# A change to a kernel

A Trainium2 kernel in raw Bass. Each change is traced through the code before it is run; then its result is given, and at the end why.

## The inputs

From the reference program:

~~~python
kernel_name = 'mk_seq_postln_d1_jaxref_r4_1dbf8a'
~~~

The reference program's inputs, by name, type and shape:

~~~text
L0_attn_x: float32 [2, 2048, 256]
L0_attn_norm1_scale: float32 [256]
L0_attn_norm2_scale: float32 [256]
L0_attn_Wq: float32 [256, 256]
L0_attn_bq: float32 [256]
L0_attn_Wk: float32 [256, 256]
L0_attn_bk: float32 [256]
L0_attn_Wv: float32 [256, 256]
L0_attn_bv: float32 [256]
L0_attn_Wg: float32 [256, 256]
L0_attn_bg: float32 [256]
L0_attn_Wo: float32 [256, 256]
L0_attn_bo: float32 [256]
L0_attn_router_W: float32 [256, 8]
L0_attn_router_b: float32 [8]
L0_attn_W1: float32 [8, 256, 1024]
L0_attn_b1: float32 [8, 1024]
L0_attn_W2: float32 [8, 1024, 256]
L0_attn_b2: float32 [8, 256]
L0_ffn_ln_gamma: float32 [256]
L0_ffn_ln_beta: float32 [256]
L0_ffn_router_w: float32 [8, 256]
L0_ffn_w12: float32 [8, 2048, 256]
L0_ffn_w3: float32 [8, 256, 1024]
~~~

## The kernel

This version passes the check below. Parts that the changes do not touch are left out, as marked.

~~~python
from contextlib import ExitStack
import numpy as np
import concourse.bass as bass
from concourse import mybir
F32 = mybir.dt.float32
F32R = mybir.dt.float32r
BF16 = mybir.dt.bfloat16
I32 = mybir.dt.int32
ALU = mybir.AluOpType
ACT = mybir.ActivationFunctionType
AX_X = mybir.AxisListType.X
P = 128
BATCH, SEQ, D = 2, 2048, 256
N = BATCH * SEQ
NT = N // P
TPB = NT // BATCH
KD = D // P
H, DK = 16, 16
HALF = DK // 2
CHUNK = 64
E = 8
HPH = P // DK
SW = P + HPH
HID = 1024
NF = HID // P
CAP = 1280
SLOTS = E * CAP
TILES_E = CAP // P
UW = 256
UPE = CAP // UW
UNITS = E * UPE
UT = UW // P
# ... lines 33 to 43 stand in the diff
C_TOK = C_REV + E
C_DUMP = C_TOK + 2 * NT
C_SEG = C_DUMP + SC
C_META = C_SEG + E * NT
C_EPS = C_META + 6
C_N = C_EPS + 2
CT = 8
CHUNKS = NT // CT
ACT_SHARE = (5, 4)
def by_act(c, T):
    return T % CT < ACT_SHARE[c]
def shape_constants():
# ... lines 56 to 63 left out
    token = r[:, None] * NT + np.arange(NT)[None, :] + 1
    for choice in range(2):
        share = [0.5 if by_act(choice, T) else 1.0 for T in range(NT)]
        c[:, C_TOK + choice * NT:C_TOK + (choice + 1) * NT] = token * np.array(share)[None, :]
# ... lines 68 to 71 left out
    half = np.arange(HALF, dtype=np.float32) / np.float32(HALF)
# ... lines 73 to 77 left out
def by_partition(dram):
    return dram[0:N].rearrange("(p t) d -> p t d", t=NT)
def after(eng, sem, count, passed=None):
    if isinstance(count, int) and count <= 0:
        return
    eng.wait_ge(sem, count)
    if passed is not None:
        eng.sem_inc(passed, 1)
# ... lines 86 to 97 left out
def add_plain(nc, pool, io, X, kept, g):
    t = slice(g * 8, (g + 1) * 8)
    for b in range(2):
        pool.wait_ge(kept[f"x1{b}"], 16 * (g + 1) * 4)
    nc.gpsimd.dma_start(by_partition(io["acc1"])[:, t, :], X[:, t, :], accum_op=ALU.add).then_inc(kept["plus"], 16)
def attention_phase(nc, bank, io, X, xn, x1, kept, LGA, cst, small, wraw, ws0):
    used = []
    with ExitStack() as ctx:
        def sb(name, shape, dt=F32):
            return ctx.enter_context(nc.sbuf_tensor("A_" + name, shape, dt))
        def sem(name):
            used.append(nc.alloc_semaphore(name="A_" + name))
            return used[-1]
# ... lines 111 to 122 left out
        mhalf = sb("mhalf", [P, 4])
        less1 = sb("less1", [P, 1])
        warm = sb("warm", [P, 1])
# ... lines 126 to 149 left out
        s_wh, s_wl, s_wrs, s_bob, s_cst, s_vz0, s_half, s_wt, s_wte, s_wx, s_wxe = map(
            sem, ("wh", "wl", "wrs", "bob", "cst", "vz0", "half", "wt", "wte", "wx", "wxe"))
        s_ssq1, s_r1, s_tx, s_xT, s_xl = map(sem, ("ssq1", "r1", "tx", "xT", "xl"))
        s_pj0, s_pjv, s_pjg, s_qk, s_ra, s_rb, s_rot = map(sem, ("pj0", "pjv", "pjg", "qk", "ra", "rb", "rot"))
        s_ex, s_phi, s_vf, s_vz, s_gt, s_th, s_lx, s_xbx = map(sem, ("ex", "phi", "vf", "vz", "gt", "th", "lx", "xbx"))
        s_tq, s_qT, s_sa, s_mk, s_num = map(sem, ("tq", "qT", "sa", "mk", "num"))
        s_den, s_rden, s_ng, s_og = map(sem, ("den", "rden", "ng", "og"))
        s_to, s_oT, s_wo, s_xb, s_x1 = map(sem, ("to", "oT", "wo", "xb", "x1"))
# ... lines 158 to 180 left out
        block = ctx.enter_context(nc.Block(no_gpsimd_drain=True))
# ... lines 182 to 559 left out
        def sb(name, shape, dt=F32):
            return ctx.enter_context(nc.sbuf_tensor(f"{tag}_{name}", shape, dt))
        def sem(name):
            return ctx.enter_context(nc.semaphore(f"{tag}_{name}"))
        self.nc, self.bank, self.io, self.first, self.IDX, self.cst, self.bias = nc, bank, io, first, IDX, cst, bias
        self.LG = LG
# ... lines 566 to 586 left out
        self.row = sb("row", [P, 2, NT, STEPS], F32R)
# ... lines 588 to 597 left out
        nc, cst = self.nc, self.cst
# ... lines 599 to 609 left out
        shape = [P, CT, E, TILES_E]
# ... lines 611 to 619 left out
        nc, cst = self.nc, self.cst
        V = nc.vector
        LG, META, best, eq, oh = self.LG, self.META, self.best, self.eq, self.oh
        lg = LG[:, :, :] if self.first else self.bank[0][:, D:D + NT * E].rearrange("p (t e) -> p t e", e=E)
        revc = cst[:, C_REV:C_REV + E].unsqueeze(1).to_broadcast([P, NT, E])
        done = [0]
# ... lines 626 to 688 left out
        chain(V.scalar_tensor_tensor(out=self.free[:, :], in0=v_ps, scalar=0.0, in1=cst[:, C_DUMP:C_DUMP + SC],
                                     op0=ALU.is_equal, op1=ALU.mult))
        V.scalar_tensor_tensor(out=self.IDX[:, 0:SC], in0=v_ps, scalar=-1.0, in1=self.free[:, :], op0=ALU.add, op1=ALU.add)
    def place(self, pe):
        nc, bank = self.nc, self.bank
# ... lines 694 to 711 left out
def routing_phase(nc, bank, io, X, kept, LG, IDX, cst, small, wrg, fold, used):
    with ExitStack() as ctx:
        R = Routing(nc, bank, ctx, io, "R1", True, LG, IDX, cst, small["rbias"])
# ... lines 715 to 717 left out
        s_one, s_beta, s_fps, s_fold = [ctx.enter_context(nc.semaphore(f"R1_{k}")) for k in ("one", "beta", "fps", "fold")]
        block = ctx.enter_context(nc.Block(no_gpsimd_drain=True))
        @block.sync
        def _(sp):
            R.store(sp)
        @block.gpsimd
        def _(pool):
            nc.gpsimd.memset(ones[:, :], 1.0).then_inc(s_one, 1)
            add_plain(nc, pool, io, X, kept, NT // 8 - 1)
            R.constants(pool)
            nc.clear_and_free_semaphores(used)
        @block.scalar
        def _(act):
            for k in range(KD):
                nc.scalar.activation(wrg[:, k, :], wr2[:, k, :], ACT.Copy, scale=scb[:, k:k + 1]).then_inc(s_beta, 1)
                nc.scalar.activation(beta[:, k, :], cst[:, C_ID:C_ID + P], ACT.Identity, scale=0.0,
                                     bias=scb[:, KD + k:KD + k + 1]).then_inc(s_beta, 1)
            act.wait_ge(s_fps, 1)
            nc.scalar.activation(fold[:, :, :], bank[5][:, 0:2 * E].rearrange("p (a e) -> p a e", a=2), ACT.Copy).then_inc(s_fold, 1)
            R.rows(act)
        @block.vector
        def _(dve):
            R.select(dve)
        @block.tensor
        def _(pe):
            pe.wait_ge(s_beta, 2 * KD)
            pe.wait_ge(s_one, 1)
            for k in range(KD):
                nc.tensor.matmul(bank[5][:, 0:E], beta[:, k, :], wr2[:, k, :], start=(k == 0), stop=(k == KD - 1))
            for k in range(KD):
                ins = nc.tensor.matmul(bank[5][:, E:2 * E], ones[:, :], wrg[:, k, :], start=(k == 0), stop=(k == KD - 1))
            ins.then_inc(s_fps, 1)
            R.place(pe)
def expert_phase(nc, bank, passed, io, tag, glu, X, ysb, s_ys, s_head, kept, IDX, scb, cst, wraw, ws):
    row_dram, acc_dram, meta_dram, w_dram = ((io["acc1"], io["acc2"], io["meta2"], io["w_ffn"]) if glu else
# ... lines 753 to 756 left out
    with ExitStack() as ctx:
        def sb(name, shape, dt=F32):
            return ctx.enter_context(nc.sbuf_tensor(f"{tag}_{name}", shape, dt))
        def sem(name):
            return ctx.enter_context(nc.semaphore(f"{tag}_{name}"))
# ... lines 762 to 765 left out
        gate = sb("gate", [P, SC])
# ... lines 767 to 770 left out
        sg = sb("sg", [P, 4, UW]) if glu else None
        yraw = None if glu else sb("yraw", [P, UT, D])
        warm = sb("warm", [P, 1])
        b1 = None if glu else sb("b1", [P, E * NF])
        b2 = None if glu else sb("b2", [P, E, D])
        s_ld, s_gx, s_gm, s_gp, s_gt, s_tg, s_xr, s_xh, s_xl = map(
            sem, ("ld", "gx", "gm", "gp", "gt", "tg", "xr", "xh", "xl"))
        s_hd, s_sg, s_hh, s_hl = map(sem, ("hd", "sg", "hh", "hl"))
        s_hm, s_xgn = (sem("hm"), sem("xgn")) if glu else (None, None)
        s_y, s_ye, s_yb, s_yf, s_wld, s_wh, s_wl = map(sem, ("y", "ye", "yb", "yf", "wld", "wh", "wl"))
        s_pass_pe, s_pass_sp = passed["pe"], passed["sp"]
        RING = 4
        s_free = s_hm if glu else s_sg
        b_y, b_t = bank[4:6], bank[6]
        t_ps = b_t[:, :].rearrange("p (k n) -> p k n", k=KD)
        ident = cst[:, C_ID:C_ID + P]
        next_w = 0 if glu else 1536
        def experts(eng, unit, at_expert=None):
            def one(e, s, last):
# ... lines 790 to 803 stand in the diff
            if not glu:
                sp.dma_start(b1[:, :], io["b1"]).then_inc(s_ld, 16)
                sp.dma_start(b2[:, :, :].rearrange("p e d -> p (e d)"), io["b2"].partition_broadcast(P)).then_inc(s_ld, 16)
            sp.wait_ge(s_tg, 1)
            def next_weights(e, s, last):
                if not last:
                    after(sp, s_wl, e * 4 + 4, s_pass_sp)
                    sp.dma_start(wraw[:, 0:4 * qw], w_dram[bass.ds(e + 1, 1)].rearrange("a p n -> p (a n)")).then_inc(s_wld, 16)
                elif not glu:
                    sp.wait_ge(s_wl, e * 4 + 4)
                    sp.dma_start(wraw[:, :], io["w_ffn"][0]).then_inc(s_wld, 16)
            with sp.Fori(0, E // 2 - 1) as ee:
                for s in range(2):
# ... lines 817 to 826 stand in the diff
                return bass.IndirectOffsetOnAxis(ap=IDX[:, u * UT + j:u * UT + j + 1], axis=0)
            def x_rows(u):
                for j in range(UT):
                    nc.gpsimd.indirect_dma_start(out=xg[:, j, :], out_offset=None, in_=row_dram,
                                                 in_offset=at_slots(u, j)).then_inc(s_gx, 16)
            def meta_rows(u):
                for j in range(UT):
                    nc.gpsimd.indirect_dma_start(out=mg[:, j, :], out_offset=None, in_=meta_dram,
                                                 in_offset=at_slots(u, j)).then_inc(s_gm, 16)
            def add_rows(u, each=False):
                for j in range(UT):
                    if each:
                        pool.wait_ge(s_yb, UT * (u + 1) + j + 1)
                    nc.gpsimd.indirect_dma_start(out=acc_dram, out_offset=at_slots(u, j), in_=ysb[:, j, :], in_offset=None,
# ... lines 841 to 846 stand in the diff
            x_rows(0)
            meta_rows(0)
            free_rows(1)
            x_rows(1)
            pool.wait_ge(s_gt, 1)
# ... lines 852 to 858 stand in the diff
                    pool.wait_ge(s_gt, u + 2)
                    meta_rows(u + 2)
                if u > 0:
                    pool.wait_ge(s_ys, 16 * UT * u)
                pool.sem_inc(s_yf, 1)
                if u == UNITS - 1:
                    add_rows(u, each=True)
# ... lines 866 to 871 stand in the diff
                for k in range(KD):
                    nc.scalar.activation(xraw[:, k, :], t_ps[:, k, :], ACT.Identity, scale=scb[:, k:k + 1],
                                         bias=scb[:, KD + k:KD + k + 1]).then_inc(s_xr, 1)
            nc.scalar.activation(warm[:, :], cst[:, C_EPS:C_EPS + 1], ACT.Silu if glu else ACT.Gelu)
            act.sem_inc(s_sg, RING)
            act.sem_inc(s_yb, UT)
            if glu:
                act.sem_inc(s_ye, UT)
            else:
                act.wait_ge(s_ld, 16 * 2)
            def normal_rows(n):
                act.wait_ge(s_gm, n * (16 * UT))
                act.wait_ge(s_gx, n * (16 * UT))
                for j in range(UT):
                    nc.scalar.activation(xgn[:, j, :], xg[:, j, :], ACT.Identity, scale=mg[:, j, 4:5],
                                         bias=mg[:, j, 5:6]).then_inc(s_xgn, 1)
            if glu:
                normal_rows(1)
            act.wait_ge(s_tg, 1)
            raw_rows()
            def unit(e, c, u, s, width, more):
                for f in range(NF):
                    g = u * NF + f
                    if glu and more and f == NF // 2:
                        act.wait_ge(s_tg, u + 1)
                        normal_rows(u + 2)
                    act.wait_ge(s_hd, g + 1)
                    ps = bank[f % RING]
                    if glu:
                        act.wait_ge(s_hm, g + 1)
                        nc.scalar.activation(sg[:, f % RING, :], ps[:, 0:UW], ACT.Silu).then_inc(s_sg, 1)
                    else:
                        act.wait_ge(s_hl, g + 1)
                        nc.scalar.activation(hraw[:, f % RING, :], ps[:, 0:UW], ACT.Gelu,
                                             bias=b1[:, bass.ds(e * NF + f, 1)]).then_inc(s_sg, 1)
                if more:
                    act.wait_ge(s_tg, u + 2)
                    act.wait_ge(s_xl, u + 1)
                    raw_rows()
                if width:
                    act.wait_ge(s_wld, e * 16 + 16)
# ... lines 913 to 926 stand in the diff
                                             scale=gate[:, bass.ds(u * UT + j, 1)]).then_inc(s_ye, 1)
                    act.wait_ge(s_ye, u * UT + 2 * UT)
                    act.sem_inc(s_yb, UT)
                else:
                    for j in range(UT):
                        act.wait_ge(s_ye, u * UT + (UT + j + 1))
                        nc.scalar.activation(ysb[:, j, :], yraw[:, j, :], ACT.Copy,
                                             scale=gate[:, bass.ds(u * UT + j, 1)]).then_inc(s_yb, 1)
            experts(act, unit)
        @block.vector
        def _(dve):
            V = nc.vector
            def split_rows(n):
                dve.wait_ge(s_xr, 2 * n)
                V.tensor_copy(xT[:, 0, :, :], xraw[:, :, :]).then_inc(s_xh, 1)
                dve.wait_ge(s_xh, n)
                V.tensor_tensor(xT[:, 1, :, :], xraw[:, :, :], xT[:, 0, :, :].bitcast(F32), ALU.subtract).then_inc(s_xl, 1)
            def gates(e, n):
                dve.wait_ge(s_gm, n * (16 * UT) + 16 * UT)
                if not isinstance(n, int):
                    dve.wait_ge(s_gt, n)
                V.scalar_tensor_tensor(out=gm[:, :, :], in0=mg[:, :, 0:2], scalar=cst[:, bass.ds(e + C_REV, 1)], in1=mg[:, :, 2:4],
# ... lines 949 to 954 stand in the diff
                dve.sem_inc(s_hm, RING)
            dve.sem_inc(s_wl, 4)
            if not glu:
                dve.sem_inc(s_ye, UT)
                dve.wait_ge(s_ld, 16 * 2)
            split_rows(1)
            def unit(e, c, u, s, width, more):
                def product(f):
                    dve.wait_ge(s_sg, u * NF + f + 1 + RING)
                    dve.wait_ge(s_hl, u * NF + f + 1)
                    V.tensor_tensor(hraw[:, f % RING, :], sg[:, f % RING, :], bank[f % RING][:, UW:2 * UW],
                                    ALU.mult).then_inc(s_hm, 1)
                def high(f):
                    if f == 0:
                        dve.wait_ge(s_y, u + 1)
                    dve.wait_ge(s_hm if glu else s_sg, u * NF + f + 1 + RING)
                    V.tensor_copy(hT[:, 0, f, :], hraw[:, f % RING, :]).then_inc(s_hh, 1)
                def low(f):
                    dve.wait_ge(s_hh, u * NF + f + 1)
                    V.tensor_tensor(hT[:, 1, f, :], hraw[:, f % RING, :], hT[:, 0, f, :].bitcast(F32),
                                    ALU.subtract).then_inc(s_hl, 1)
                lag = 1 if glu else 0
                for f in range(NF + 1 + lag):
                    if glu and f < NF:
                        product(f)
                    if lag <= f < NF + lag:
                        high(f - lag)
                    if f > lag:
                        low(f - 1 - lag)
                if more:
                    split_rows(u + 2)
                if width:
                    dve.wait_ge(s_wh, e * 4 + c + 1)
# ... lines 988 to 994 stand in the diff
                    for j in range(UT):
                        if not more and j > 0:
                            dve.wait_ge(s_y, u + 2 + j)
                        V.tensor_tensor(yraw[:, j, :], b_y[j][:, 0:D], b2[:, bass.ds(e, 1), :].rearrange("p a d -> p (a d)"),
                                        ALU.add).then_inc(s_ye, 1)
            experts(dve, unit)
        @block.tensor
        def _(pe):
            def turn_rows(n):
                pe.wait_ge(s_xgn if glu else s_gx, n * UT if glu else n * 16 * UT)
# ... lines 1005 to 1007 left out
                ins.then_inc(s_tg, 1)
            def product(out, wts, mov, first, last):
# ... lines 1010 to 1013 left out
                return nc.tensor.matmul(out, wl, mh, start=False, stop=last)
            pe.sem_inc(s_y, 1)
            turn_rows(1)
            def unit(e, c, u, s, width, more):
                w = ws[s]
                pe.wait_ge(s_xl, u + 1)
                for f in range(NF):
                    pe.wait_ge(s_free, u * NF + f + 1)
                    for g in range(2 if glu else 1):
                        for k in range(KD):
                            at = k * (2 * HID if glu else HID) + g * HID + f * P
                            ins = product(bank[f % RING][:, g * UW:(g + 1) * UW],
                                          [w[:, a, at:at + P] for a in range(2)],
                                          [xT[:, a, k, :] for a in range(2)], k == 0, k == KD - 1)
                    ins.then_inc(s_hd, 1)
                if more:
                    turn_rows(u + 2)
                pe.wait_ge(s_ye, u * UT + UT)
                def second(f, j):
                    pe.wait_ge(s_hl, u * NF + f + 1 + RING)
                    return product(b_y[j][:, 0:D], [hT[:, a, f, j * P:(j + 1) * P] for a in range(2)],
                                   [w[:, a, w2_at + f * D:w2_at + (f + 1) * D] for a in range(2)], f == 0, f == NF - 1)
                if more:
                    for f in range(NF):
                        for j in range(UT):
                            ins = second(f, j)
                    ins.then_inc(s_y, 1)
                else:
                    for j in range(UT):
                        for f in range(NF):
                            ins = second(f, j)
                        ins.then_inc(s_y, 1)
# ... lines 1046 to 1051 left out
    for _ in range(count):
        nc.tensor.matmul(spare[:, :], w[:, 0, 0:P], w[:, 0, 0:4 * P], start=True, stop=True)
def between_phase(nc, bank, io, X, LG, IDX, cst, wrg, fold, ws0, s_ys, s_head):
    with ExitStack() as ctx:
        def sb(name, shape, dt=F32):
            return ctx.enter_context(nc.sbuf_tensor(f"C1_{name}", shape, dt))
        def sem(name):
            return ctx.enter_context(nc.semaphore(f"C1_{name}"))
        bias = sb("bias", [P, NT, E])
        R = Routing(nc, bank, ctx, io, "R2", False, LG, IDX, cst, bias)
        META = R.META
        st = sb("st", [P, 2, G, 6])
        mv = sb("mv", [P, 2, G, 2])
        sd = sb("sd", [P, 2, G, 2])
        rs = sb("rs", [P, NT])
        nb = sb("nb", [P, NT])
        aT = sb("aT", [P, 2, G, KD, P])
        warm = sb("warm", [P, 1])
        s_ldx = s_head + [sem(f"ldx{g}") for g in range(HEAD, GROUPS)]
        s_bs, s_mv, s_sd, s_rs, s_nb, s_x2, s_tr, s_aT, s_rt = map(sem, ("bs", "mv", "sd", "rs", "nb", "x2", "tr", "aT", "rt"))
        s_sa, s_base = map(sem, ("sa", "base"))
        ident = cst[:, C_ID:C_ID + P]
        eps, eps2 = cst[:, C_EPS:C_EPS + 1], cst[:, C_EPS + 1:C_EPS + 2]
# ... lines 1075 to 1077 left out
        block = ctx.enter_context(nc.Block(no_gpsimd_drain=True))
        @block.sync
        def _(sp):
            sp.wait_ge(s_ys, 16 * UT * UNITS)
            for g in range(HEAD, GROUPS):
                t = slice(g * G, (g + 1) * G)
                sp.dma_start(X[:, t, :], by_partition(io["acc1"])[:, t, :]).then_inc(s_ldx[g], 16)
            for g in range(GROUPS):
                t = slice(g * G, (g + 1) * G)
                sp.wait_ge(s_x2, (g + 1) * G)
                sp.dma_start(by_partition(io["acc2"])[:, t, :], X[:, t, :]).then_inc(s_sa, 16)
            R.store(sp)
            sp.wait_ge(s_sa, 16 * GROUPS)
        @block.gpsimd
        def _(pool):
            R.constants(pool)
            for g in range(GROUPS):
                pool.wait_ge(s_nb, g + 1)
                for r in range(G):
                    n = g * G + r
                    pool.wait_ge(s_tr, n + 1)
                    nc.gpsimd.tensor_scalar(X[:, n, :], X[:, n, :], rs[:, n:n + 1], nb[:, n:n + 1], ALU.mult, ALU.add).then_inc(s_x2, 1)
        @block.scalar
        def _(act):
            nc.scalar.activation(warm[:, :], eps, ACT.Sqrt)
            def roots(g):
                act.wait_ge(s_mv, (g + 1) * G)
                if g >= 2:
                    act.wait_ge(s_rs, 2 * (g - 1))
                nc.scalar.activation(sd[:, g % 2, :, 0], mv[:, g % 2, :, 1], ACT.Sqrt, bias=eps).then_inc(s_sd, 1)
                nc.scalar.activation(sd[:, g % 2, :, 1], mv[:, g % 2, :, 1], ACT.Sqrt, bias=eps2, scale=1.0 + EPS).then_inc(s_sd, 1)
            def evict(g):
                if g >= 2:
                    act.wait_ge(s_rt, (g - 1) * G)
                for r in range(G):
                    act.wait_ge(s_tr, g * G + r + 1)
                    nc.scalar.activation(aT[:, g % 2, r, :, :], turned(g * G + r), ACT.Copy).then_inc(s_aT, 1)
            for g in range(GROUPS):
                evict(g)
                roots(g)
            R.rows(act)
        @block.vector
        def _(dve):
            V = nc.vector
            def moments(g):
                dve.wait_ge(s_ldx[g], 16)
                for r in range(G):
                    V.bn_stats(st[:, g % 2, r, :], X[:, g * G + r, :]).then_inc(s_bs, 1)
                if g >= 1:
                    scales(g - 1)
                if g >= 2:
                    dve.wait_ge(s_sd, 2 * (g - 1))
                for r in range(G):
                    dve.wait_ge(s_bs, g * G + r + 1)
                    V.bn_aggr(mv[:, g % 2, r, :], st[:, g % 2, r, :]).then_inc(s_mv, 1)
            def scales(g):
                t = slice(g * G, (g + 1) * G)
                dve.wait_ge(s_sd, 2 * (g + 1))
                V.reciprocal(rs[:, t], sd[:, g % 2, :, 0]).then_inc(s_rs, 1)
                V.reciprocal(META[:, t, 4], sd[:, g % 2, :, 1]).then_inc(s_rs, 1)
                dve.wait_ge(s_rs, 2 * g + 2)
                dve.wait_ge(s_mv, (g + 1) * G)
                V.scalar_tensor_tensor(out=META[:, t, 5], in0=mv[:, g % 2, :, 0], scalar=-1.0, in1=META[:, t, 4], op0=ALU.mult, op1=ALU.mult)
                V.scalar_tensor_tensor(out=nb[:, t], in0=mv[:, g % 2, :, 0], scalar=-1.0, in1=rs[:, t],
                                       op0=ALU.mult, op1=ALU.mult).then_inc(s_nb, 1)
# ... lines 1143 to 1145 left out
            dve.wait_ge(s_nb, GROUPS)
            V.tensor_tensor(bias[:, :, :], META[:, :, 5].unsqueeze(2).to_broadcast([P, NT, E]),
                            fold[:, 1, :].unsqueeze(1).to_broadcast([P, NT, E]), ALU.mult).then_inc(s_base, 1)
            dve.wait_ge(s_base, 1)
            V.tensor_tensor(bias[:, :, :], bias[:, :, :], fold[:, 0, :].unsqueeze(1).to_broadcast([P, NT, E]), ALU.add).then_inc(s_base, 1)
# ... lines 1151 to 1153 left out
        @block.tensor
        def _(pe):
            def turn(n):
                pe.wait_ge(s_ldx[n // G], 16)
                if n >= 5:
                    pe.wait_ge(s_aT, n - 4)
                for k in range(KD):
                    ins = nc.tensor.transpose(turned(n)[:, k, :], X[:, n, k * P:(k + 1) * P], ident)
                ins.then_inc(s_tr, 1)
            def logits(n):
                pe.wait_ge(s_aT, n + 1)
                for k in range(KD):
                    ins = nc.tensor.matmul(bank[0][:, D + n * E:D + (n + 1) * E], aT[:, n // G % 2, n % G, k, :], wrg[:, k, :],
                                           start=(k == 0), stop=(k == KD - 1))
                ins.then_inc(s_rt, 1)
            for n in range(NT + 3):
                if n < NT:
                    turn(n)
                keep_busy(nc, bank[7], ws0, 1)
# ... lines 1173 to 1261 stand in the diff
            return ctx.enter_context(nc.sbuf_tensor(name, shape, dt))
# ... lines 1263 to 1269 stand in the diff
        wrg, fold = sb("wrg", [P, KD, E]), sb("fold", [P, 2, E])
        kept = {k: ctx.enter_context(nc.semaphore(f"kept_{k}")) for k in ("xn0", "xn1", "x10", "x11", "plus")}
        ysb = sb("ysb", [P, UT, D])
        LG = sb("LG", [P, NT, E])
        IDX = sb("IDX", [P, SC], I32)
        cst = sb("cst", [P, C_N])
        small = {"rbias": sb("rbias", [P, E]), "sc_moe": sb("sc_moe", [P, 2 * KD]), "sc_ffn": sb("sc_ffn", [P, 2 * KD]),
                 "wr2": sb("wr2", [P, KD, E])}
        wraw = sb("wraw", [P, 4 * 1536])
        ws0 = sb("ws0", [P, 2, 6144], F32R)
# ... lines 1280 to 1290 stand in the diff
    g = {k: np.asarray(v) for k, v in inputs.items()}
    def column(v):
        return v.reshape(KD, P).T
    w1 = g["L0_attn_W1"].reshape(E, KD, P, HID).transpose(0, 2, 1, 3).reshape(E, P, -1)
    w2 = g["L0_attn_W2"].reshape(E, NF, P, D).transpose(0, 2, 1, 3).reshape(E, P, -1)
    w12 = g["L0_ffn_w12"].transpose(0, 2, 1).reshape(E, KD, P, 2 * HID).transpose(0, 2, 1, 3).reshape(E, P, -1)
    w3 = g["L0_ffn_w3"].transpose(0, 2, 1).reshape(E, NF, P, D).transpose(0, 2, 1, 3).reshape(E, P, -1)
    consts, rope = shape_constants()
    arrays = {
        "x": g["L0_attn_x"],
        "consts": consts,
        "rope": rope,
        "wqkvg": np.concatenate([g[f"L0_attn_W{c}"] for c in "qkvg"], axis=1),
# ... lines 1304 to 1306 left out
        "cols": np.concatenate([column(g[f"L0_attn_{c}"]) for c in ("norm1_scale", "norm2_scale", "bo")], axis=1),
        "wr1": g["L0_attn_router_W"],
        "rb": g["L0_attn_router_b"],
        "w_moe": np.concatenate([w1, w2], axis=2),
        "b1": g["L0_attn_b1"].reshape(E * NF, P).T,
        "b2": g["L0_attn_b2"].reshape(-1),
        "sc_moe": np.concatenate([column(g["L0_attn_norm2_scale"]), np.zeros((P, KD), np.float32)], axis=1),
        "sc_ffn": np.concatenate([column(g["L0_ffn_ln_gamma"]), column(g["L0_ffn_ln_beta"])], axis=1),
        "wr2": g["L0_ffn_router_w"].T,
        "w_ffn": np.concatenate([w12, w3], axis=2),
    }
# ... lines 1318 to 1326 stand in the diff
~~~

## The check

Each version is built for the chip and then run in the instruction-level simulator with its race detector on. The run must end, and the outputs must be finite and agree with the reference within bounds. A version can fail by a data race, a semaphore race, a deadlock, NaN or inf, wrong values, a read of memory that it has not written, or a refusal by the build. The simulator fills memory that was never written with NaN and refuses most reads of bytes that still belong to an earlier tile.

## Change 1, to the kernel above

~~~diff
--- before.py
+++ after.py
@@ -33,11 +33,17 @@
 G = 4
 GROUPS = NT // G
 HEAD = (UPE - 1) * UW // (G * P)
+LAST_U = (E - 1) * UPE
+FIX = UPE * UT
+F_SPANS = [(0, 11), (11, 22), (22, NT)]
+FIX_AT = [13, 26, 38, 40]
+SPAN_AT = [11, 24, 36]
 SC = E * TILES_E
 STEPS = P + 2
 EPS = 1e-5
 CLAMP = 10000.0
 ROWS = N + 2 * P
+OUT_ROWS = N + FIX * P
 C_ID, C_TRI, C_MASK = 0, P, 2 * P
 C_IOTA = C_MASK + SW
 C_REV = C_IOTA + STEPS
@@ -790,14 +796,31 @@
                 if at_expert:
                     at_expert(e, s, last)
                 width = next_w if last else qw
-                with eng.Fori(0, UPE - 1) as c:
-                    unit(e, c, e * UPE + c, s, width, True)
+                if last and glu:
+                    for c in range(UPE - 1):
+                        unit(e, c, e * UPE + c, s, width, True)
+                else:
+                    with eng.Fori(0, UPE - 1) as c:
+                        unit(e, c, e * UPE + c, s, width, True)
                 unit(e, UPE - 1, e * UPE + (UPE - 1), s, 0, not last)
             with eng.Fori(0, E // 2 - 1) as ee:
                 for s in range(2):
                     one(ee * 2 + s, s, False)
             one(E - 2, 0, False)
             one(E - 1, 1, True)
+        if glu:
+            s_ldx = [sem(f"ldx{k}") for k in range(len(F_SPANS))]
+            s_old = [sem(f"old{k}") for k in range(3)]
+            s_half, s_bs, s_mv, s_eps, s_rs, s_xp, s_out = map(sem, ("half", "bs", "mv", "eps", "rs", "xp", "out"))
+            s_z, s_fix, s_sd, s_rc, s_last, s_put, s_oi = map(sem, ("z", "fix", "sd", "rc", "last", "put", "oi"))
+            z = wraw[:, 0:FIX * D].rearrange("p (n d) -> p n d", d=D)
+            st, mv = sb("st", [P, NT + FIX, 6]), sb("mv", [P, NT + FIX, 2])
+            ve, rs, sd = sb("ve", [P, NT + FIX]), sb("rs", [P, NT + FIX]), sb("sd", [P, UT])
+            mhalf = sb("mhalf", [P, 16])
+            slot, slot_p, slot_pf = sb("slot", [P, FIX]), sb("slot_p", [P, FIX], I32), sb("slot_pf", [P, FIX])
+            token, apart, OIDX = sb("token", [P, FIX]), sb("apart", [P, FIX]), sb("OIDX", [P, FIX], I32)
+            rows_out = io["out"][0:N].rearrange("(t p) d -> p t d", p=P)
+            row = [X[:, n, :] for n in range(NT)] + [z[:, n, :] for n in range(FIX)]
         block = ctx.enter_context(nc.Block(no_gpsimd_drain=True))
         @block.sync
         def _(sp):
@@ -817,10 +840,22 @@
                     next_weights(ee * 2 + s, s, False)
             next_weights(E - 2, 0, False)
             next_weights(E - 1, 1, True)
-            sp.wait_ge(s_ys, 16 * UT * (UNITS - 1))
-            for g in range(HEAD):
-                t = slice(g * G, (g + 1) * G)
-                sp.dma_start(X[:, t, :], by_partition(acc_dram)[:, t, :]).then_inc(s_head[g], 16)
+            if glu:
+                sp.wait_ge(s_ys, 16 * UT * LAST_U)
+                for k, (a, b) in enumerate(F_SPANS):
+                    if k > 0:
+                        sp.wait_ge(s_tg, LAST_U + 1 + k)
+                    sp.dma_start(X[:, a:b, :], by_partition(acc_dram)[:, a:b, :]).then_inc(s_ldx[k], 16)
+                for a, b in F_SPANS:
+                    sp.wait_ge(s_xp, b)
+                    sp.dma_start(rows_out[:, a:b, :], X[:, a:b, :]).then_inc(s_out, 16)
+                sp.wait_ge(s_out, 16 * len(F_SPANS))
+                sp.wait_ge(s_put, 16 * FIX)
+            else:
+                sp.wait_ge(s_ys, 16 * UT * (UNITS - 1))
+                for g in range(HEAD):
+                    t = slice(g * G, (g + 1) * G)
+                    sp.dma_start(X[:, t, :], by_partition(acc_dram)[:, t, :]).then_inc(s_head[g], 16)
         @block.gpsimd
         def _(pool):
             def at_slots(u, j):
@@ -841,6 +876,64 @@
                                                  compute_op=ALU.add).then_inc(s_ys, 16)
             def free_rows(n):
                 pool.wait_ge(s_xgn if glu else s_tg, n * UT if glu else n)
+            def normal(rows, aggregated, done):
+                a, b = rows
+                pool.wait_ge(s_mv, aggregated)
+                nc.gpsimd.tensor_scalar(ve[:, a:b], mv[:, a:b, 1], EPS, None, ALU.add).then_inc(s_eps, 1)
+                roots[0] += 1
+                pool.wait_ge(s_eps, roots[0])
+                nc.gpsimd.tensor_tensor(rs[:, a:b], ve[:, a:b], mhalf[:, 0:b - a], ALU.pow).then_inc(s_rs, 1)
+                pool.wait_ge(s_rs, roots[0])
+                for n in range(a, b):
+                    nc.gpsimd.tensor_scalar(row[n], row[n], mv[:, n, 0:1], rs[:, n:n + 1], ALU.subtract, ALU.mult).then_inc(done, 1)
+            def old_rows(k):
+                for j in range(UT):
+                    nc.gpsimd.indirect_dma_start(out=z[:, k * UT + j, :], out_offset=None, in_=acc_dram,
+                                                 in_offset=at_slots(LAST_U + k, j)).then_inc(s_old[(k + 1) // 2], 16)
+            def put_rows(n):
+                nc.gpsimd.indirect_dma_start(out=io["out"], out_offset=bass.IndirectOffsetOnAxis(ap=OIDX[:, n:n + 1], axis=0),
+                                             in_=z[:, n, :], in_offset=None).then_inc(s_put, 16)
+            def fix(k):
+                return NT + k * UT, NT + (k + 1) * UT
+            def next_rows(u):
+                free_rows(u)
+                x_rows(u)
+                pool.wait_ge(s_gt, u)
+                meta_rows(u)
+            def last_expert():
+                next_rows(LAST_U + 2)
+                pool.wait_ge(s_ys, 16 * UT * LAST_U)
+                pool.sem_inc(s_yf, 1)
+                pool.wait_ge(s_wl, 4 * E)
+                old_rows(0)
+                normal(F_SPANS[0], SPAN_AT[0], s_xp)
+                next_rows(LAST_U + 3)
+                old_rows(1)
+                old_rows(2)
+                normal(F_SPANS[1], SPAN_AT[1], s_xp)
+                next_rows(LAST_U + 4)
+                old_rows(3)
+                old_rows(4)
+                normal(F_SPANS[2], SPAN_AT[2], s_xp)
+                for k in range(2):
+                    normal(fix(k), FIX_AT[k], s_fix)
+                pool.wait_ge(s_out, 16 * len(F_SPANS))
+                pool.wait_ge(s_oi, 8)
+                for k in range(4):
+                    if k >= 2:
+                        normal(fix(k), FIX_AT[k], s_fix)
+                    pool.wait_ge(s_fix, (k + 1) * UT)
+                    for j in range(UT):
+                        put_rows(k * UT + j)
+                for j in range(UT):
+                    pool.wait_ge(s_last, j + 1)
+                    put_rows(4 * UT + j)
+            roots = [0]
+            if glu:
+                for k in range(UPE):
+                    nc.gpsimd.memset(apart[:, k * UT:(k + 1) * UT], float(k * UT * P)).then_inc(s_half, 1)
+                nc.gpsimd.memset(mhalf[:, :], -0.5).then_inc(s_half, 1)
+                pool.wait_ge(s_half, UPE + 1)
             if kept:
                 for b in range(2):
                     pool.wait_ge(kept[f"xn{b}"], 16 * NT // 2)
@@ -852,7 +945,7 @@
             meta_rows(1)
             if kept:
                 pool.wait_ge(kept["plus"], 16 * NT // 8)
-            for u in range(UNITS):
+            for u in range(LAST_U if glu else UNITS):
                 if u + 2 < UNITS:
                     free_rows(u + 2)
                     x_rows(u + 2)
@@ -866,6 +959,8 @@
                 else:
                     pool.wait_ge(s_yb, UT * (u + 2))
                     add_rows(u)
+            if glu:
+                last_expert()
         @block.scalar
         def _(act):
             def raw_rows():
@@ -913,14 +1008,16 @@
                     act.wait_ge(s_y, e * UPE + 1)
                     nc.scalar.activation(ws[1 - s][:, 0, bass.ds(c * width, width)], wraw[:, bass.ds(c * width, width)],
                                          ACT.Copy).then_inc(s_wh, 1)
+                if glu and not more:
+                    nc.scalar.activation(warm[:, :], cst[:, C_EPS:C_EPS + 1], ACT.Sqrt)
+                    for j in range(UT):
+                        n = NT + FIX - UT + j
+                        act.wait_ge(s_mv, n + 1)
+                        nc.scalar.activation(sd[:, j:j + 1], mv[:, n, 1:2], ACT.Sqrt, bias=cst[:, C_EPS:C_EPS + 1]).then_inc(s_sd, 1)
+                    return
                 act.wait_ge(s_gt, u + 1)
                 act.wait_ge(s_yf, u + 1)
-                if glu and not more:
-                    for j in range(UT):
-                        act.wait_ge(s_y, u + 2 + j)
-                        nc.scalar.activation(ysb[:, j, :], b_y[j][:, 0:D], ACT.Copy,
-                                             scale=gate[:, u * UT + j:u * UT + j + 1]).then_inc(s_yb, 1)
-                elif glu:
+                if glu:
                     act.wait_ge(s_y, u + 2)
                     for j in range(UT):
                         nc.scalar.activation(ysb[:, j, :], b_y[j][:, 0:D], ACT.Copy,
@@ -949,6 +1046,55 @@
                                        op0=ALU.is_equal, op1=ALU.mult).then_inc(s_gp, 1)
                 dve.wait_ge(s_gp, n + 1)
                 V.tensor_tensor(gate[:, bass.ds(n * UT, UT)], gm[:, :, 0], gm[:, :, 1], ALU.add).then_inc(s_gt, 1)
+            stats = [0]
+            def measure(a, b):
+                for n in range(a, b):
+                    V.bn_stats(st[:, n, :], row[n]).then_inc(s_bs, 1)
+                for n in range(a, b):
+                    stats[0] += 1
+                    dve.wait_ge(s_bs, stats[0])
+                    V.bn_aggr(mv[:, n, :], st[:, n, :]).then_inc(s_mv, 1)
+            def tokens_of_slots():
+                slots = IDX[:, LAST_U * UT:LAST_U * UT + FIX]
+                V.tensor_copy(slot[:, :], slots).then_inc(s_oi, 1)
+                V.tensor_scalar(slot_p[:, :], slots, 5, None, ALU.logical_shift_right).then_inc(s_oi, 1)
+                dve.wait_ge(s_oi, 2)
+                dve.wait_ge(s_half, UPE)
+                V.tensor_copy(slot_pf[:, :], slot_p[:, :]).then_inc(s_oi, 1)
+                V.tensor_scalar(token[:, :], slot[:, :], float(P), None, ALU.mult).then_inc(s_oi, 1)
+                dve.wait_ge(s_oi, 4)
+                V.scalar_tensor_tensor(out=token[:, :], in0=slot_pf[:, :], scalar=1.0 - P * NT, in1=token[:, :],
+                                       op0=ALU.mult, op1=ALU.add).then_inc(s_oi, 1)
+                V.tensor_tensor(apart[:, :], apart[:, :], slot[:, :], ALU.add).then_inc(s_oi, 1)
+                dve.wait_ge(s_oi, 6)
+                V.scalar_tensor_tensor(out=slot[:, :], in0=slot[:, :], scalar=float(N), in1=apart[:, :],
+                                       op0=ALU.is_ge, op1=ALU.mult).then_inc(s_oi, 1)
+                dve.wait_ge(s_oi, 7)
+                V.tensor_tensor(OIDX[:, :], token[:, :], slot[:, :], ALU.max).then_inc(s_oi, 1)
+            def add_old(k):
+                dve.wait_ge(s_old[(k + 1) // 2], 16 * UT * (1 if k == 0 else 2))
+                dve.wait_ge(s_yb, UT * (LAST_U + k + 2))
+                for j in range(UT):
+                    V.tensor_tensor(z[:, k * UT + j, :], z[:, k * UT + j, :], ysb[:, j, :], ALU.add).then_inc(s_z, 1)
+                dve.wait_ge(s_z, (k + 1) * UT)
+                dve.sem_inc(s_yf, 1)
+                measure(NT + k * UT, NT + (k + 1) * UT)
+            def finish(u):
+                dve.wait_ge(s_old[2], 16 * UT * 2)
+                dve.wait_ge(s_gt, u + 1)
+                for j in range(UT):
+                    n = 4 * UT + j
+                    dve.wait_ge(s_y, u + 2 + j)
+                    V.scalar_tensor_tensor(out=z[:, n, :], in0=b_y[j][:, 0:D], scalar=gate[:, u * UT + j:u * UT + j + 1], in1=z[:, n, :],
+                                           op0=ALU.mult, op1=ALU.add).then_inc(s_z, 1)
+                    dve.wait_ge(s_z, n + 1)
+                    measure(NT + n, NT + n + 1)
+                    dve.wait_ge(s_sd, j + 1)
+                    V.reciprocal(rs[:, NT + n:NT + n + 1], sd[:, j:j + 1]).then_inc(s_rc, 1)
+                    dve.wait_ge(s_rc, j + 1)
+                    dve.wait_ge(s_mv, NT + n + 1)
+                    V.tensor_scalar(z[:, n, :], z[:, n, :], mv[:, NT + n, 0:1], rs[:, NT + n:NT + n + 1],
+                                    ALU.subtract, ALU.mult).then_inc(s_last, 1)
             gates(0, 0)
             dve.sem_inc(s_hl, RING)
             if glu:
@@ -988,7 +1134,18 @@
                     V.tensor_tensor(ws[1 - s][:, 1, bass.ds(c * width, width)], wraw[:, bass.ds(c * width, width)],
                                     ws[1 - s][:, 0, bass.ds(c * width, width)].bitcast(F32), ALU.subtract).then_inc(s_wl, 1)
                 if more:
-                    gates(e + 1 if isinstance(c, int) else e, u + 1)
+                    gates(e + 1 if isinstance(c, int) and c == UPE - 1 else e, u + 1)
+                if glu and isinstance(u, int) and u >= LAST_U:
+                    k = u - LAST_U
+                    if k == 0:
+                        tokens_of_slots()
+                    else:
+                        add_old(k - 1)
+                    if k < len(F_SPANS):
+                        dve.wait_ge(s_ldx[k], 16)
+                        measure(*F_SPANS[k])
+                    if not more:
+                        finish(u)
                 if not glu:
                     dve.wait_ge(s_y, u + 2)
                     dve.wait_ge(s_yb, u * UT + UT)
@@ -1173,89 +1330,6 @@
                 if n >= 3:
                     logits(n - 3)
             R.place(pe)
-def final_phase(nc, io, X, cst, s_ys, s_head):
-    with ExitStack() as ctx:
-        def sb(name, shape, dt=F32):
-            return ctx.enter_context(nc.sbuf_tensor(f"C2_{name}", shape, dt))
-        def sem(name):
-            return ctx.enter_context(nc.semaphore(f"C2_{name}"))
-        st = sb("st", [P, NT, 6])
-        mv = sb("mv", [P, NT, 2])
-        sd = sb("sd", [P, GROUPS, G])
-        rs = sb("rs", [P, GROUPS, G])
-        nb = sb("nb", [P, GROUPS, G])
-        xo = sb("xo", [P, NT, D])
-        warm = sb("warm", [P, 1])
-        s_ldx = s_head + [sem(f"ldx{g}") for g in range(HEAD, GROUPS)]
-        s_bs, s_mv, s_sd, s_rs, s_nb, s_xo, s_xp, s_out = map(sem, ("bs", "mv", "sd", "rs", "nb", "xo", "xp", "out"))
-        eps = cst[:, C_EPS:C_EPS + 1]
-        rows = io["out"].rearrange("b s d -> (b s) d").rearrange("(t p) d -> p t d", p=P)
-        block = ctx.enter_context(nc.Block(no_gpsimd_drain=True))
-        @block.sync
-        def _(sp):
-            sp.wait_ge(s_ys, 16 * UT * UNITS)
-            for g in range(HEAD, GROUPS):
-                t = slice(g * G, (g + 1) * G)
-                sp.dma_start(X[:, t, :], by_partition(io["acc2"])[:, t, :]).then_inc(s_ldx[g], 16)
-            for g in range(GROUPS):
-                t = slice(g * G, (g + 1) * G)
-                sp.wait_ge(s_xo, (g + 1) * G // 2)
-                sp.wait_ge(s_xp, (g + 1) * G // 2)
-                sp.dma_start(rows[:, t, :], xo[:, t, :]).then_inc(s_out, 16)
-            sp.wait_ge(s_out, 16 * GROUPS)
-        @block.scalar
-        def _(act):
-            nc.scalar.activation(warm[:, :], eps, ACT.Sqrt)
-            def root(g):
-                act.wait_ge(s_mv, (g + 1) * G)
-                nc.scalar.activation(sd[:, g, :], mv[:, g * G:(g + 1) * G, 1], ACT.Sqrt, bias=eps).then_inc(s_sd, 1)
-            def normal(g):
-                act.wait_ge(s_nb, g + 1)
-                for r in range(0, G, 2):
-                    nc.scalar.activation(xo[:, g * G + r, :], X[:, g * G + r, :], ACT.Identity, scale=rs[:, g, r:r + 1],
-                                         bias=nb[:, g, r:r + 1]).then_inc(s_xo, 1)
-            for g in range(HEAD):
-                root(g)
-            for g in range(HEAD):
-                normal(g)
-            for g in range(HEAD, GROUPS + 1):
-                if g < GROUPS:
-                    root(g)
-                if g > HEAD:
-                    normal(g - 1)
-        @block.gpsimd
-        def _(pool):
-            for g in range(GROUPS):
-                pool.wait_ge(s_nb, g + 1)
-                for r in range(1, G, 2):
-                    nc.gpsimd.tensor_scalar(xo[:, g * G + r, :], X[:, g * G + r, :], rs[:, g, r:r + 1], nb[:, g, r:r + 1],
-                                            ALU.mult, ALU.add).then_inc(s_xp, 1)
-        @block.vector
-        def _(dve):
-            V = nc.vector
-            def scales(g):
-                dve.wait_ge(s_sd, g + 1)
-                V.reciprocal(rs[:, g, :], sd[:, g, :]).then_inc(s_rs, 1)
-                dve.wait_ge(s_rs, g + 1)
-                dve.wait_ge(s_mv, (g + 1) * G)
-                V.scalar_tensor_tensor(out=nb[:, g, :], in0=mv[:, g * G:(g + 1) * G, 0], scalar=-1.0, in1=rs[:, g, :],
-                                       op0=ALU.mult, op1=ALU.mult).then_inc(s_nb, 1)
-            def moments(g, between=None):
-                dve.wait_ge(s_ldx[g], 16)
-                for r in range(G):
-                    V.bn_stats(st[:, g * G + r, :], X[:, g * G + r, :]).then_inc(s_bs, 1)
-                if between is not None:
-                    scales(between)
-                for r in range(G):
-                    dve.wait_ge(s_bs, g * G + r + 1)
-                    V.bn_aggr(mv[:, g * G + r, :], st[:, g * G + r, :]).then_inc(s_mv, 1)
-            for g in range(HEAD):
-                moments(g)
-            for g in range(HEAD):
-                scales(g)
-            for g in range(HEAD, GROUPS):
-                moments(g, g - 1 if g > HEAD else None)
-            scales(GROUPS - 1)
 def build(nc, io):
     with ExitStack() as ctx:
         def sb(name, shape, dt=F32):
@@ -1263,7 +1337,7 @@
         bank = [ctx.enter_context(nc.psum_tensor(f"bank{i}", [P, 512], F32)) for i in range(8)]
         passed = {e: ctx.enter_context(nc.semaphore(f"passed_{e}")) for e in ("pool", "act", "pe", "sp")}
         ys = [ctx.enter_context(nc.semaphore(f"ys{i}")) for i in range(2)]
-        head = [[ctx.enter_context(nc.semaphore(f"head{i}{g}")) for g in range(HEAD)] for i in range(2)]
+        head = [ctx.enter_context(nc.semaphore(f"head{g}")) for g in range(HEAD)]
         X = sb("X", [P, NT, D])
         xn = sb("xn", [P, 2, D])
         x1 = sb("x1", [P, 2, DX])
@@ -1280,11 +1354,10 @@
         used = attention_phase(nc, bank, io, X, xn, x1, kept, LG, cst, small, wraw, ws0)
         routing_phase(nc, bank, io, X, kept, LG, IDX, cst, small, wrg, fold, used)
         with nc.sbuf_tensor("ws1a", [P, 2, 4096], F32R) as ws1:
-            expert_phase(nc, bank, passed, io, "E1", False, X, ysb, ys[0], head[0], kept, IDX, small["sc_moe"], cst, wraw, (ws0, ws1))
-        between_phase(nc, bank, io, X, LG, IDX, cst, wrg, fold, ws0, ys[0], head[0])
+            expert_phase(nc, bank, passed, io, "E1", False, X, ysb, ys[0], head, kept, IDX, small["sc_moe"], cst, wraw, (ws0, ws1))
+        between_phase(nc, bank, io, X, LG, IDX, cst, wrg, fold, ws0, ys[0], head)
         with nc.sbuf_tensor("ws1b", [P, 2, 6144], F32R) as ws1:
-            expert_phase(nc, bank, passed, io, "E2", True, X, ysb, ys[1], head[1], None, IDX, small["sc_ffn"], cst, wraw, (ws0, ws1))
-        final_phase(nc, io, X, cst, ys[1], head[1])
+            expert_phase(nc, bank, passed, io, "E2", True, X, ysb, ys[1], None, None, IDX, small["sc_ffn"], cst, wraw, (ws0, ws1))
 def kernel(**inputs):
     import concourse.bacc as bacc
     from concourse.bass_utils import run_bass_kernel_spmd
@@ -1318,9 +1391,9 @@
     arrays = {f"in_{k}": np.ascontiguousarray(v) for k, v in arrays.items()}
     nc = bacc.Bacc("TRN2", target_bir_lowering=False, num_devices=1)
     io = {k[3:]: nc.dram_tensor(k, v.shape, mybir.dt.from_np(v.dtype), kind="ExternalInput").ap() for k, v in arrays.items()}
-    io["out"] = nc.dram_tensor("out_0", (BATCH, SEQ, D), F32, kind="ExternalOutput").ap()
+    io["out"] = nc.dram_tensor("out_0", (OUT_ROWS, D), F32, kind="ExternalOutput").ap()
     for name, width in (("xn1", D), ("acc1", D), ("acc2", D), ("meta1", 4), ("meta2", 6)):
         io[name] = nc.dram_tensor(name, (ROWS, width), F32, kind="Internal").ap()
     build(nc, io)
     r = run_bass_kernel_spmd(nc, [arrays], core_ids=[0])
-    return r.results[0]["out_0"]
+    return r.results[0]["out_0"][0:N].reshape(BATCH, SEQ, D)
~~~

### Trace

1. The diff, hunk by hunk.
- Constants: LAST_U = 35, FIX = 10, three spans of X tiles, FIX_AT, SPAN_AT, OUT_ROWS = 4096 + 1280 = 5376.
- `experts`: with glu, the last expert's c loop is unrolled in Python, so u is the int 35..39.
- Allocations (glu): 20 semaphores; `z` over `wraw`; st, mv, ve, rs, sd, mhalf, slot, token, apart, OIDX.
- sync: loads X from acc2 in three spans, stores them to out, waits on s_out and s_put.
- gpsimd: `last_expert` replaces units 35..39 of the loop.
- scalar: unit 39 computes two Sqrts and returns; ysb is no longer written there.
- vector: measure, tokens_of_slots, add_old, finish; the expert chosen in `gates`.
- `final_phase` removed; `head` flattened; `out` is 2-D and sliced on return.

2. Space. New tiles per partition: 1008 + 336 + 168 + 168 + 8 + 64 + 6 × 40 = 1992 bytes. The visible large tiles of E2 (X 32 KiB, wraw 24, ws0 and ws1 48 each, hT 16 and smaller ones) come to about 198 KiB, leaving several KiB below the 208 KiB that the Trainium skill gives in its SBUF size table. Growth is small. `z` needs 2560 of wraw's 6144 floats.

3. Is wraw free when `z` is gathered? Pool runs `pool.wait_ge(s_wl, 4 * E)` = 32. DVE adds 4 at the start, then 4 for each of experts 0..6: 4 + 28 = 32. Each of those DVE reads follows a wait on s_wh, so the ACT reads are covered too. Expert 7 has width 0, and SP loads nothing after expert 7's weights. That wait closes it.

4. Row prefetch. The loop now ends at u = 34, having issued x_rows(36) and meta_rows(36). `next_rows` takes 37, 38, 39. For 37, s_xgn ≥ 74 comes from normal_rows(37) in ACT unit 35, and s_gt ≥ 37 from gates(36) in DVE unit 35. ACT unit 38 calls normal_rows(40), needing s_gm 40·32, which meta_rows(39) supplies. All 40 units are fetched.

5. `gates` with int n skips `dve.wait_ge(s_gt, n)`, now for 36..39. Can gm be overwritten under its previous reader? meta_rows(n) is issued only after Pool waits s_gt ≥ n, and DVE waits s_gm for n, so gates(n-1) is complete. For c = 0..3 of expert 7 the expert stays e; with c = 4 in expert 6 it is 7 for unit 35. Both are right.

6. ysb hand-over. Pool increments s_yf 35 times in the loop and once in last_expert after s_ys ≥ 1120 (35 units × 32): 36. ACT unit 35 waits 36, writes ysb, and raises s_yb to 74 (2 initial + 36 × 2). add_old(0) waits `UT * (LAST_U + k + 2)` = 74, adds, waits s_z ≥ 2, and increments s_yf to 37 for ACT unit 36. Units 36 to 38 follow alike with 76, 78, 80. Could Pool's and DVE's increments of s_yf meet the same wait? DVE's first comes after ACT passed 36, so they are ordered.

7. Does the chain cycle?
- DVE unit 35 does gates(36) before its wait on s_ldx[0], so Pool leaves next_rows(37).
- s_ldx[0] needs s_ys 1120, from add_rows(34), already issued, which needs only ACT unit 34.
- Unit 36: gates(37) precedes add_old(0). Pool does old_rows(0), normalises span 0 at s_mv 11, then next_rows(38) on s_gt 38.
- SP loads span 1 after s_tg 37, from PE in unit 35, and span 2 after 38.
- Unit 37: add_old(1) needs s_old[1] = 64, both gathers, issued after next_rows(38), which needs only unit 36's middle and gates(37).
- Unit 38: old_rows(3) and (4) follow next_rows(39) and normal of span 1; neither needs unit 38.
- Unit 39: ACT goes straight to its s_mv waits; PE waits s_ye ≥ 80, given by unit 38. PE raises s_y to 41 and 42, as finish waits.
No cycle appears.

8. Count of s_mv: span 0 gives 11; two fix rows 13; span 1 24; 26; span 2 (10 tiles) 36; 38; 40; finish 41 and 42. FIX_AT and SPAN_AT agree exactly. finish waits NT + n + 1 with n = 8, 9, and ACT waits the same 41 and 42. s_z reaches 8 in add_old(3), then 9 and 10.

9. s_old[0] is waited at 32, s_old[1] and [2] at 64, s_out at 48, s_put at 160: each the full total. Pool's own waits are similar: ve before pow via s_eps, rs before use via s_rs, mhalf via s_half ≥ 6. DVE reads apart after s_half ≥ 5, and the five apart memsets precede mhalf on that queue.

10. Output indices. A row of acc2 is 32p + t, the token 128t + p. `token` = 128·slot + (slot >> 5)(1 − 4096) = 4096p + 128t + p − 4096p, correct and exact in fp32. For a dump slot 4096 + d with d < 256, token is at most 4103, and for t = 31 it is below the slot; max therefore takes slot + 256k, at most 4096 + 255 + 1024 = 5375, inside 5376. The dump rows stay apart between units. s_oi goes 2, 4, 6, 7, 8 with a wait at each dependence; Pool waits 8. The shift reads and writes int32, so raw bits apply.

11. Order of writes to out. Bulk stores wait s_xp 11, 22, 32. Pool waits s_out ≥ 48 before any put_rows, so corrected rows land last. A token sits once in expert 7's slots, so scatters do not overlap. z is normalised before each put: s_fix 2, 4, 6, 8, then s_last 1, 2. SP stays until s_put 160.

12. finish on legality: one PSUM input (bank 4 or 5), z and gate from SBUF. PE writes bank 5 while DVE reads bank 4; no shared bank. In unit 39 ACT touches neither. Pool only takes SBUF operands.

13. Do the gathered dump rows of acc2 hold written data? Lines that fill them are left out. The passing add_rows already accumulated into such rows, and what they give now reaches only rows at or above N, which `[0:N]` drops. The values of a dump row stay within its own row, since bn_stats runs along the free dimension.

14. Removed code: E2's s_head and final_phase waits went together; the head branch is only under `else`. s_ys of E2 stops at 1120, and no wait asks for more. With u at most 34 in glu, the `UNITS - 1` branch is not reached there.

15. Weighing: no fault found. The riskiest access is the reuse of wraw as `z`, closed by `pool.wait_ge(s_wl, 4 * E)`. Next come the scatters over the bulk stores, closed by `pool.wait_ge(s_out, 16 * len(F_SPANS))`. Residual doubt lies in unwritten dump rows that the printed lines do not settle. The forecast is a pass.

Verdict before the run: it passes the check (chance of passing: 77 in 100).

### Result

The version passed the check. It also gave the right result on a Trainium2 chip.

## Why change 1 passed

A near version failed with a data race:

~~~text
RaceCondition: Single-core race (core 0)
WRITE(out_0) without proper synchronization with prior op WRITE(out_0) that updates E2_put to 80, but this WRITE only waited on E2_put >= 0. Both are SDMA packets (numbered per (queue, engine) ring, over the whole run, in the order their producers registered them): prior is packet #488 on SWDGE queue 0 (qPoolDynamic) engine 13; current is packet #490 on SWDGE queue 0 (qPoolDynamic) engine 13: same ring (engine 13), but no packet from #488 up to (not including) #490 carries DMB or WB, and a bit on the later packet itself orders nothing before it. Remedy: DMB or WB on the earlier packet (or one  [cut]
[cut]
~~~

From that version to this one (the hunks that bear on the fault; 2 others are left out):

~~~diff
--- before.py
+++ after.py
@@ -44,4 +44,5 @@
 CLAMP = 10000.0
 ROWS = N + 2 * P
+OUT_ROWS = N + FIX * P
 C_ID, C_TRI, C_MASK = 0, P, 2 * P
 C_IOTA = C_MASK + SW
@@ -930,6 +931,8 @@
             roots = [0]
             if glu:
+                for k in range(UPE):
+                    nc.gpsimd.memset(apart[:, k * UT:(k + 1) * UT], float(k * UT * P)).then_inc(s_half, 1)
                 nc.gpsimd.memset(mhalf[:, :], -0.5).then_inc(s_half, 1)
-                pool.wait_ge(s_half, 1)
+                pool.wait_ge(s_half, UPE + 1)
             if kept:
                 for b in range(2):
@@ -1057,4 +1060,5 @@
                 V.tensor_scalar(slot_p[:, :], slots, 5, None, ALU.logical_shift_right).then_inc(s_oi, 1)
                 dve.wait_ge(s_oi, 2)
+                dve.wait_ge(s_half, UPE)
                 V.tensor_copy(slot_pf[:, :], slot_p[:, :]).then_inc(s_oi, 1)
                 V.tensor_scalar(token[:, :], slot[:, :], float(P), None, ALU.mult).then_inc(s_oi, 1)
@@ -1062,7 +1066,9 @@
                 V.scalar_tensor_tensor(out=token[:, :], in0=slot_pf[:, :], scalar=1.0 - P * NT, in1=token[:, :],
                                        op0=ALU.mult, op1=ALU.add).then_inc(s_oi, 1)
-                V.scalar_tensor_tensor(out=slot[:, :], in0=slot[:, :], scalar=float(N), in1=slot[:, :],
+                V.tensor_tensor(apart[:, :], apart[:, :], slot[:, :], ALU.add).then_inc(s_oi, 1)
+                dve.wait_ge(s_oi, 6)
+                V.scalar_tensor_tensor(out=slot[:, :], in0=slot[:, :], scalar=float(N), in1=apart[:, :],
                                        op0=ALU.is_ge, op1=ALU.mult).then_inc(s_oi, 1)
-                dve.wait_ge(s_oi, 6)
+                dve.wait_ge(s_oi, 7)
                 V.tensor_tensor(OIDX[:, :], token[:, :], slot[:, :], ALU.max).then_inc(s_oi, 1)
             def add_old(k):
@@ -1386,5 +1392,5 @@
     nc = bacc.Bacc("TRN2", target_bir_lowering=False, num_devices=1)
     io = {k[3:]: nc.dram_tensor(k, v.shape, mybir.dt.from_np(v.dtype), kind="ExternalInput").ap() for k, v in arrays.items()}
-    io["out"] = nc.dram_tensor("out_0", (ROWS, D), F32, kind="ExternalOutput").ap()
+    io["out"] = nc.dram_tensor("out_0", (OUT_ROWS, D), F32, kind="ExternalOutput").ap()
     for name, width in (("xn1", D), ("acc1", D), ("acc2", D), ("meta1", 4), ("meta2", 6)):
         io[name] = nc.dram_tensor(name, (ROWS, width), F32, kind="Internal").ap()
~~~

The place most easily broken is `put_rows`. Pool issues scatters to `out` with no wait on `s_put` between them, so any two that name one row race. The DMA skill page gives the rule: two DMAs, even on one engine's queue, are ordered in their writes only by a completion wait.

Token rows do not repeat within expert 7, but empty slots carry dump indices. The filling of `C_DUMP` is left out; `ROWS = N + 2 * P` points to 256 dump rows.

In the near version a dump slot kept its own number, so empty slots in different units of the last expert could name the same row. Its message fits: E2_put reaches 80 with the fifth scatter (5 × 16), n = 4, the first of unit k = 2. The later write waited on `E2_put >= 0`. It is likely n = 6, the same tile place one unit later; the message names no index.

This version fills `apart` with `float(k * UT * P)`, that is 0, 256, 512, 768 and 1024, and adds the slot. `ALU.is_ge, op1=ALU.mult` keeps the sum only where the slot is at least N. Each unit then has its own 256 rows, and `OUT_ROWS = N + FIX * P` = 5376 holds the largest, 5375. `dve.wait_ge(s_half, UPE)` orders the memsets before the read. `[0:N]` drops these rows on return.

The trace in hindsight. The forecast was right. Step 10 decided it: it worked out the token formula, the limit 5375 and "The dump rows stay apart between units", the property the near version lacked. 

Step 15 ranked `wraw` reuse as riskiest and did not name scatter against scatter, the place where the near version failed. Step 11's reason, that a token sits once, covers real tokens only; empty slots rest on step 10. That d stays below 256, and that the two tiles of one unit differ, rests on the left-out filling of `C_DUMP`; step 10 assumed the first and did not ask the second.

Step 13 also rested on left-out lines. The simulator pass settles its doubt for the simulator, and the chip run gave right results.

To carry over. When scattered writes with no wait between them replace an accumulate or a plain store, check that padding slots, not only real tokens, name distinct destination rows across all scatters in flight, and that the output is large enough for them.
